# A change to a kernel

A Trainium2 kernel in Tile. Each change is traced through the code before it is run; then its result is given, and at the end why.

## The inputs

The reference program's inputs, by name, type and shape:

~~~text
L0_attn_x: float32 [4, 2048, 256]
L0_attn_qkv_w: float32 [256, 768]
L0_attn_qkv_b: float32 [768]
L0_attn_out_w: float32 [256, 256]
L0_attn_out_b: float32 [256]
L0_ffn_gate_w: float32 [16, 256]
L0_ffn_gate_bias: float32 [16]
L0_ffn_w1: float32 [16, 192, 256]
L0_ffn_w2: float32 [16, 256, 192]
L0_ffn_w3: float32 [16, 192, 256]
L0_ffn_ws1: float32 [192, 256]
L0_ffn_ws2: float32 [256, 192]
L0_ffn_ws3: float32 [192, 256]
L0_c: float32 [4, 256]
L0_wmod: float32 [256, 1536]
~~~

## The kernel

This version passes the check below. Parts that the changes do not touch are left out, as marked.

~~~python
from contextlib import ExitStack
import concourse.bass as bass
import concourse.tile as tile
from concourse import mybir
from concourse.masks import make_causal_mask, make_identity
from concourse._compat import with_exitstack
F32 = mybir.dt.float32
FR = mybir.dt.float32r
BF = mybir.dt.bfloat16
U32 = mybir.dt.uint32
I32 = mybir.dt.int32
AF = mybir.ActivationFunctionType
ALU = mybir.AluOpType
AX = mybir.AxisListType
P = 128
B, T, D = 4, 2048, 256
H, HD = 16, 16
NG = 4
BT = 512
HB = BT // 2
NQ = T // BT
NB = B * NQ
E, I = 16, 192
EW = 2 * 2 * I + 2 * D
N = B * T
TT = 512
REG = N + TT
NT = (4 * N + E * (TT - 1)) // TT
ROW = D + 4 + 4 + 8
VG = 4 * (HD + 1) + 16
# ... lines 31 to 40 stand in the diff
        if len(self.queue) == 1:
# ... lines 42 to 63 stand in the diff
    ctx: ExitStack,
    tc: tile.TileContext,
    x: bass.AP,
    qkv_w: bass.AP,
    qkv_b: bass.AP,
    out_w: bass.AP,
    out_b: bass.AP,
    gate_w: bass.AP,
    gate_bias: bass.AP,
    w_all: bass.AP,
    c: bass.AP,
    wmod: bass.AP,
    rope: bass.AP,
    before: bass.AP,
    small: bass.AP,
    out: bass.AP,
):
    nc = tc.nc
    PSUM = bass.MemoryType.PSUM
    EN = mybir.EngineType
    const = ctx.enter_context(tc.tile_pool(name="const", bufs=1))
    dram = ctx.enter_context(tc.tile_pool(name="dram", bufs=1, space=bass.MemoryType.DRAM))
    ident = const.tile([P, P], F32, name="ident")
    make_identity(nc, ident)
    mhalf = const.tile([P, 4], F32, name="mhalf")
# ... lines 89 to 99 left out
    befb = const.tile([P, E, E], BF, name="befb")
    nc.vector.tensor_copy(befb, bef)
# ... lines 102 to 104 left out
    earlier = const.tile([P, P], BF, name="earlier")
    nc.gpsimd.memset(earlier, 1.0)
    nc.gpsimd.affine_select(
        out=earlier, in_=earlier, compare_op=ALU.is_gt, fill=0.0, base=0,
        pattern=[[1, P]], channel_multiplier=-1,
    )
    ones = const.tile([P, P], BF, name="ones")
    nc.vector.memset(ones, 1.0)
# ... lines 113 to 133 left out
    def gate(pool, g, name):
        sign = pool.tile(list(g.shape), F32, name=f"sign{name}")
        nc.vector.tensor_scalar(sign, g, 0.0, 2.0, ALU.is_ge, ALU.mult)
# ... lines 137 to 160 left out
        nc.vector.tensor_copy(mod, pm)
        nc.vector.tensor_scalar_add(mod[:, 2:4, :], mod[:, 2:4, :], 1.0)
        rows = mw.tile([B, 4, D], F32, name="rows")
        for m in range(4):
            pr = mp.tile([B, D], F32, name=f"pr{m}")
            for k in range(2):
                nc.tensor.matmul(
                    pr,
                    lhsT=sg[:, k, :],
                    rhs=wm[:, k, (2 + m) * D : (3 + m) * D],
                    start=(k == 0),
                    stop=(k == 1),
                )
            nc.vector.tensor_copy(rows[:, m, :], pr)
        nc.vector.tensor_scalar_add(rows[:, 2, :], rows[:, 2, :], 1.0)
        gate(mw, rows[:, 0, :], "a")
        gate(mw, rows[:, 3, :], "b")
        rowd = dram.tile([B, 4 * D], F32, name="rowd")
        nc.sync.dma_start(rowd, rows.rearrange("b m d -> b (m d)"))
    x1d = [dram.tile([P, 4 * D], F32, name=f"x1d{n}") for n in range(NB)]
    hTd = [dram.tile([P, 2 * BT], F32, name=f"hTd{n}") for n in range(NB)]
    rowx = const.tile([P, NB, 4, 4], U32, name="rowx")
    run = const.tile([P, E], F32, name="run")
    nc.vector.tensor_copy(run, first)
    between = const.tile([1, 1], F32, name="between")
# ... lines 186 to 200 stand in the diff
        return xn
    def transposed(rows, to, pools, psum, tag, evict):
# ... lines 203 to 209 stand in the diff
                    pt[:, t * P : (t + 1) * P], rows[:, t, k * P : (k + 1) * P], ident
                )
            evict(hT[:, k, :], pt, k)
        return hT
# ... lines 214 to 224 stand in the diff
        nc.vector.tensor_add(prs[:, :, 3:5], sg[:, :, 0:2], sg[:, :, 2:4])
# ... lines 226 to 232 stand in the diff
            own = v.unsqueeze(3).to_broadcast(full)
# ... lines 234 to 256 stand in the diff
        rg = yield from ranks(gs, 4, None)
        am = tp.tile([P, 4, E], BF, tag="am", name="am")
        nc.vector.tensor_scalar(
            am.rearrange("p t (g e) -> p (t g) e", e=4),
            rg.rearrange("p t g -> p (t g)").unsqueeze(2).to_broadcast([P, 16, 4]),
            2.0,
# ... lines 263 to 291 stand in the diff
            nc.sync.dma_start(
# ... lines 293 to 313 stand in the diff
                nc.tensor.matmul(
                    lg[:, t, :],
                    lhsT=hT[:, k, t * P : (t + 1) * P],
                    rhs=gwT[:, k, :],
                    start=(k == 0),
# ... lines 319 to 341 stand in the diff
            sel,
            re.unsqueeze(2).to_broadcast(full),
            iota[:, :4].unsqueeze(1).unsqueeze(3).to_broadcast(full),
# ... lines 345 to 357 stand in the diff
                got = tp.tile([P, 4, 4], F32, tag="got", name="got", bufs=1)
                nc.vector.tensor_reduce(got, each, AX.X, ALU.add)
                nc.vector.tensor_copy(rowx[:, n], got)
            else:
                nc.vector.tensor_reduce(to, each, AX.X, ALU.add)
# ... lines 363 to 371 stand in the diff
                    in_=row[:, t, :],
                    in_offset=None,
                )
# ... lines 375 to 382 stand in the diff
    with ExitStack() as actx:
        acst = actx.enter_context(tc.tile_pool(name="acst", bufs=1))
        kvp = actx.enter_context(tc.tile_pool(name="kv", bufs=3))
        xp = actx.enter_context(tc.tile_pool(name="xa", bufs=1))
        tp = actx.enter_context(tc.tile_pool(name="ta", bufs=2))
        ep = actx.enter_context(tc.tile_pool(name="ea", bufs=4))
        psp = actx.enter_context(tc.tile_pool(name="ps", bufs=3, space=PSUM))
        pop = actx.enter_context(tc.tile_pool(name="po", bufs=1, space=PSUM))
        wps = actx.enter_context(tc.tile_pool(name="wps", bufs=1, space=PSUM))
        actx.enter_context(tc.manual_schedule(engines={EN.PE, EN.Activation, EN.DVE, EN.Pool}))
        idb = acst.tile([P, P], BF, name="idb")
        nc.vector.tensor_copy(idb, ident)
        mask = acst.tile([P, 4, P], BF, name="mask")
        make_causal_mask(nc, mask[:, 0, :], NEG)
        for t in range(1, 4):
            nc.vector.tensor_copy(mask[:, t, :], mask[:, 0, :])
        pick = acst.tile([P, P], FR, name="pick")
        nc.vector.memset(pick.bitcast(F32), 0.0)
        for j in range(4):
            nc.vector.memset(pick[32 * j : 32 * j + 2, :].bitcast(F32), 1.0)
        wqkv = acst.tile([P, 2, 3 * D], F32, name="wqkv")
        nc.sync.dma_start(wqkv, qkv_w.rearrange("(k p) n -> p k n", p=P))
        bqkv = acst.tile([P, 3 * D], F32, name="bqkv")
        nc.sync.dma_start(bqkv, qkv_b.partition_broadcast(P))
        wo = acst.tile([P, 2, D], F32, name="wo")
        nc.sync.dma_start(wo, out_w)
        ob = acst.tile([P, D], F32, name="ob")
        nc.sync.dma_start(ob, out_b.partition_broadcast(P))
        rp = acst.tile([P, T // P, 2, 2, HD // 2], F32, name="rp")
        nc.sync.dma_start(rp, rope)
        mparts, mbs = [], []
        for n in range(2):
            t_ = acst.tile([P, 4, 4, 2 + NQ], F32, name=f"mparts{n}")
            nc.gpsimd.memset(t_, NEG)
            mparts.append(t_)
            t_ = acst.tile([P, 4, P], FR, name=f"mb{n}")
            nc.gpsimd.memset(t_.bitcast(F32), 0.0)
            mbs.append(t_)
        va_new = acst.tile([P, NG, 4, VG], F32, name="va")
        vh = va_new[:, :, :, : 4 * (HD + 1)].rearrange("p g t (h e) -> p g t h e", e=HD + 1)
        nc.gpsimd.memset(va_new, 0.0)
        for g in range(NG):
# ... lines 425 to 437 stand in the diff
                    pt,
                    AF.Identity,
                    bias=mod[:, k, b : b + 1],
                    scale=mod[:, 2 + k, b : b + 1],
                )
            hT = yield from transposed(xn, "hT", tp, wps, "w", evict)
            rest = None
            def lower(cols, whole, high, low):
                nc.gpsimd.tensor_tensor(
                    low[:, :, cols], whole, high[:, :, cols].bitcast(F32), ALU.subtract
                )
            def store(half, high, low):
                for c_ in range(4):
                    to = (qd, kd)[c_ // 2][n].rearrange("(h part d) t -> part h d t", part=4, d=HD)
                    to = to[:, 8 * (c_ % 2) : 8 * (c_ % 2) + 8]
                    for part in range(4):
                        of = (high, low, *((high, low) if c_ < 2 else (low, high)))[part]
                        nc.sync.dma_start(
                            to[part][:, :, half * HB : (half + 1) * HB], of[:, c_, :].bitcast(F32)
# ... lines 457 to 463 stand in the diff
                        pq, lhsT=lT[k], rhs=wqkv[:, k, : 2 * D], start=(k == 0), stop=(k == 1)
# ... lines 465 to 476 stand in the diff
                        pv, lhsT=lT[k], rhs=wqkv[:, k, 2 * D :], start=(k == 0), stop=(k == 1)
                    )
                nc.vector.tensor_add(
                    vh[:, :, t, :, 1:],
                    pv.rearrange("p (g h e) -> p g h e", g=NG, e=HD),
                    bqkv[:, 2 * D :].rearrange("p (g h e) -> p g h e", g=NG, e=HD),
                )
                parts = qk.rearrange("p (h e two) -> p h e two", e=HD // 2, two=2)
# ... lines 485 to 491 stand in the diff
                        parts[:, :, :, s].unsqueeze(2).to_broadcast(full),
                        rp[:, qb * 4 + t, s].unsqueeze(1).to_broadcast(full),
                        ALU.mult,
# ... lines 495 to 504 stand in the diff
                        pt[:, c_, :],
                        xr[:, 8 * c_ : 8 * c_ + 8, :].rearrange("p h d -> p (h d)"),
                        ident,
                    )
                if t % 2 == 0:
                    high = tp.tile([P, 4, HB], FR, tag="high", name="high", bufs=1)
                    low = tp.tile([P, 4, HB], FR, tag="low", name="low", bufs=1)
                cols = slice(t % 2 * P, (t % 2 + 1) * P)
                nc.scalar.copy(high[:, :, cols], pt)
# ... lines 514 to 522 stand in the diff
        units = [[(n, g)] for n in range(NQ) for g in range(NG)]
        for n in range(NQ, NB, NQ):
            for pair in ((1, 2), (0, 3)):
                units += [[(n + k, g) for k in pair] for g in range(NG)]
        def pairs(rows, g):
            return rows[2 * g * P : (2 * g + 2) * P, :].rearrange("(q p) t -> p q t", p=P)
        def load(u):
            qt = kvp.tile([P, 2, 2, BT], FR, tag="qt", name="qt")
            for k, (n, g) in enumerate(units[u]):
                nc.sync.dma_start(qt[:, k].bitcast(F32), pairs(qd[n], g))
                qts[n, g] = qt[:, k]
            b, qb = divmod(n, NQ)
            kt = kvp.tile([P, 2, T], FR, tag="kt", name="kt")
            va = kvp.tile([P, T // P, VG], F32, tag="vg", name="vg")
            for kb in range(qb + 1):
                m = b * NQ + kb
                nc.sync.dma_start(
                    kt[:, :, kb * BT : (kb + 1) * BT].bitcast(F32), pairs(kd[m], g)
                )
                nc.sync.dma_start(va[:, 4 * kb : 4 * kb + 4, :], vd[m][:, g])
            for n, g in units[u]:
                kts[n, g], vas[n, g] = kt, va
        mts, turns = {}, []
        def row_max(n, g):
            qb = n % NQ
            qt, kt = qts[n, g], kts[n, g]
            turn_ = len(turns) % 2
            turns.append((n, g))
            parts = mparts[turn_]
            for q in range(2):
                def scores(ps, t, key, width, to, start=True, stop=True):
                    for half in range(2):
                        rows = slice(64 * half, 64 * half + 64)
                        nc.tensor.matmul(
                            ps[:, half, to : to + width],
                            lhsT=qt[rows, q, t * P : (t + 1) * P],
                            rhs=kt[rows, q, key : key + width],
                            start=start,
                            stop=stop,
                            skip_group_check=True,
                        )
                def best(ps, to, width):
                    nc.vector.tensor_reduce(to, ps[:, :, :width], AX.X, ALU.max)
# ... lines 566 to 576 stand in the diff
                        ps[:, half, :],
                        lhsT=idb,
                        rhs=mask.rearrange("p t k -> p (t k)"),
                        start=True,
                        stop=False,
                        skip_group_check=True,
                    )
                for t in range(4):
                    scores(ps, t, qb * BT + t * P, P, t * P, start=False, stop=(t == 3))
                nc.vector.tensor_reduce(
                    mine[:, :, :, 0],
                    ps.rearrange("p h (t k) -> p h t k", k=P),
                    AX.X,
# ... lines 590 to 600 stand in the diff
                parts[:, :, :, : 2 + qb],
                AX.X,
                ALU.max,
# ... lines 604 to 616 stand in the diff
            mt = tp.tile([P, BT], FR, tag="mt", name="mt", bufs=3)
            nc.scalar.copy(mt, pm)
            mts[n, g] = mt
        def max_pieces(unit):
# ... lines 621 to 627 stand in the diff
                atoks[n] = tp.tile([P, 4, D], F32, tag="atok", name="atok")
            pt = wps.tile([P, 4, P], F32, tag="w", name="pot")
            for t in range(4):
                nc.tensor.transpose(pt[:, t, :], osb[:, t * P : (t + 1) * P], ident)
            each = pt.rearrange("p t (j e) -> p t j e", e=32)
            rl = tp.tile([P, 4, 4], F32, tag="rl", name="rl")
            nc.vector.reciprocal(rl, each[:, :, :, 0])
            nc.vector.tensor_tensor(
                atoks[n][:, :, 64 * g : 64 * g + 64].rearrange("p t (j e) -> p t j e", e=HD),
                each[:, :, :, 1 : HD + 1],
                rl.unsqueeze(3).to_broadcast([P, 4, 4, HD]),
                ALU.mult,
            )
            if g == NG - 1:
                ends.add(finish(n))
# ... lines 643 to 649 stand in the diff
                garow = garow.rearrange("p h a e -> p (h a e)")[:, :D]
                nc.sync.dma_start(garow, rowd[b, :D].partition_broadcast(P))
                wog = tp.tile([P, 2, D], F32, tag="wog", name="wog", bufs=1)
                nc.gpsimd.tensor_tensor(
                    wog, wo, garow.unsqueeze(1).to_broadcast([P, 2, D]), ALU.mult
                )
                obg = tp.tile([P, D], F32, tag="obg", name="obg", bufs=1)
                nc.gpsimd.tensor_tensor(obg, ob, garow, ALU.mult)
                gates["rows"] = (wog, obg)
# ... lines 659 to 677 stand in the diff
                    for k in range(2):
                        nc.tensor.matmul(
                            ps[:, t, :],
                            lhsT=aT[:, k, at : at + P],
                            rhs=wog[:, k, :],
                            start=(k == 0),
                            stop=(k == 1),
                        )
# ... lines 686 to 693 stand in the diff
        ahead.pulled = 0
        load(0)
        load(1)
        maxes.add(row_max(*units[0][0]))
        maxes.drain()
        after_max.drain()
        for n in range(1, NQ):
            ahead.add(prologue(n))
        for n in range(NQ, NB, NQ):
            for k in (1, 2, 0, 3):
                ahead.add(prologue(n + k))
        need, starts = [], [0]
        order = [n for n in range(1, NQ)]
        order += [n + k for n in range(NQ, NB, NQ) for k in (1, 2, 0, 3)]
        for u, unit in enumerate(units):
            b, qb = divmod(unit[-1][0], NQ)
            blocks = [b * NQ + k for k in range(qb + 1)]
            need.append(max([order.index(n) + 1 for n in blocks if n] + [0]))
            starts.append(starts[-1] + sum(4 * (n % NQ + 1) for n, g in unit))
        marks = [(0, 0)]
        for u in range(len(units)):
            step = starts[u - 1] - (starts[u - 1] - starts[u - 2]) // 3 if u > 1 else 0
            if need[u] > marks[-1][1]:
                marks.append((step, need[u]))
        def due(at):
            for (a0, v0), (a1, v1) in zip(marks, marks[1:]):
                if at <= a1:
                    return int(-(-PIECES * (v0 + (v1 - v0) * (at - a0) / (a1 - a0)) // 1))
            return PIECES * marks[-1][1]
        def weigh(step):
            n, g, k_, nkt, off, es, va = step
            if k_ == 0:
                pos_[0] = pop.tile([P, BT], F32, tag="po", name="po")
            po = pos_[0]
            for j in range(4):
                nc.tensor.matmul(
                    po[32 * j : 32 * j + 32, off:],
                    lhsT=va[:, k_, j * (HD + 1) : j * (HD + 1) + 32],
                    rhs=es[j // 2][:, j % 2, off:],
                    start=(k_ == 0),
                    stop=(k_ == nkt - 1),
                )
            if k_ == nkt - 1:
                osb = tp.tile([P, BT], F32, tag="osb", name="osb", bufs=1)
# ... lines 738 to 744 stand in the diff
            for n, g in unit:
                first_ = 4 * (n % NQ)
                steps_ += [
                    (n, g, k_, first_ + 4, max(0, k_ - first_) * P) for k_ in range(first_ + 4)
                ]
            share = [2.0 - st_[4] / BT for st_ in steps_[: len(steps_) - 2]]
            left = 0
            if u + 1 < len(units):
                left = max_pieces(units[u + 1])
                for n, g in units[u + 1]:
                    maxes.add(row_max(n, g))
            drawn = 0
# ... lines 757 to 764 stand in the diff
                        after_max.pull(1)
                    qt, kt, va, mt = (of.pop((n, g)) for of in (qts, kts, vas, mts))
                if s_ == len(steps_) - len(steps_) // 3 and u + 2 < len(units):
                    ahead.pull(need[u + 2] * PIECES - ahead.pulled)
                    load(u + 2)
                es = [ep.tile([P, 2, BT], F32, tag="e", name="e") for q in range(2)]
                sts = [psp.tile([P, 2, BT], F32, tag="s", name="st") for q in range(2)]
                for q in range(2):
                    for h_ in range(2):
                        rows = slice(64 * h_ + 32 * q, 64 * h_ + 32 * q + 32)
                        nc.tensor.matmul(
                            sts[q][:, h_, off:], lhsT=pick[rows, :], rhs=mt[rows, off:],
                            start=True, stop=False,
                        )
                for q in range(2):
                    for h_ in range(2):
                        rows = slice(64 * h_, 64 * h_ + 64)
                        nc.tensor.matmul(
                            sts[q][:, h_, off:],
                            lhsT=kt[rows, q, k_ * P : (k_ + 1) * P],
                            rhs=qt[rows, q, off:],
                            start=False,
                            stop=True,
                        )
                for q in range(2):
                    nc.scalar.activation(
                        es[q][:, :, off:], sts[q][:, :, off:], AF.Exp, scale=SCALE
                    )
                    if k_ >= nkt - 4:
                        nc.gpsimd.affine_select(
                            out=es[q][:, :, off : off + P],
                            in_=es[q][:, :, off : off + P],
                            compare_op=ALU.is_ge,
                            fill=0.0,
                            base=0,
                            pattern=[[0, 2], [1, P]],
                            channel_multiplier=-1,
                        )
                draw(sum(share[:s_]) + (share[s_] / 2 if s_ < len(share) else 0))
                if held is not None:
                    weigh(held)
# ... lines 806 to 821 stand in the diff
            rest.drain()
    wp = ctx.enter_context(tc.tile_pool(name="wexp", bufs=4))
    xp = ctx.enter_context(tc.tile_pool(name="xm", bufs=3))
    tp = ctx.enter_context(tc.tile_pool(name="tm", bufs=2))
    hp = ctx.enter_context(tc.tile_pool(name="hm", bufs=3))
    gup = ctx.enter_context(tc.tile_pool(name="gu", bufs=4, space=PSUM))
    yps = ctx.enter_context(tc.tile_pool(name="yps", bufs=1, space=PSUM))
    tps = ctx.enter_context(tc.tile_pool(name="tps", bufs=1, space=PSUM))
    def small_tile(name, shape):
        return tp.tile(shape, F32, name=name, bufs=1)
    nrow = small_tile("nrow", [P, E])
    nc.vector.tensor_sub(nrow, run, first)
    more = small_tile("more", [P, E, E])
    nc.vector.tensor_tensor(
        more,
        nrow.unsqueeze(2).to_broadcast([P, E, E]),
        steps.unsqueeze(1).to_broadcast([P, E, E]),
        ALU.is_gt,
    )
    ntile = small_tile("ntile", [P, E])
    nc.vector.tensor_reduce(ntile, more, AX.X, ALU.add)
    nc.vector.tensor_mul(more, bef, ntile.unsqueeze(1).to_broadcast([P, E, E]))
    upto = small_tile("upto", [P, E])
    nc.vector.tensor_reduce(upto, more, AX.X, ALU.add)
    nc.vector.tensor_add(upto, upto, ntile)
    shift = small_tile("shift", [P, E])
    nc.vector.scalar_tensor_tensor(shift, upto, float(TT), run, ALU.mult, ALU.subtract)
    last = small_tile("last", [P, 1])
    nc.vector.tensor_scalar_add(last, upto[:, E - 1 : E], -1.0)
    at = small_tile("at", [P, 1])
    nc.vector.tensor_tensor(at, last, iota_p, ALU.min)
    past = small_tile("past", [P, E])
    nc.vector.tensor_scalar(past, upto, at, None, ALU.is_le)
    tab = small_tile("tab", [P, 3])
    nc.vector.tensor_reduce(tab[:, 0:1], past, AX.X, ALU.add)
# ... lines 857 to 859 left out
    nc.vector.tensor_scalar(into, shift, -1.0, None, ALU.mult)
    nc.vector.tensor_mul(into, into, mine)
    nc.vector.tensor_reduce(tab[:, 1:2], into, AX.X, ALU.add)
    nc.vector.scalar_tensor_tensor(tab[:, 1:2], at, float(TT), tab[:, 1:2], ALU.mult, ALU.add)
    real = small_tile("real", [P, 1])
    nc.vector.tensor_tensor(real, last, iota_p, ALU.is_ge)
    nc.vector.tensor_scalar(tab[:, 2:3], tab[:, 0:1], 5.0, real, ALU.add, ALU.mult)
# ... lines 867 to 886 left out
    def load(i):
# ... lines 888 to 896 left out
        issued.append(d_)
# ... lines 898 to 923 left out
    def silu_mul(to, g, u):
        nc.scalar.activation(to, g, AF.Sigmoid)
        nc.vector.tensor_mul(to, to, g)
        nc.vector.tensor_mul(to, to, u)
# ... lines 928 to 932 left out
    def inner_b(wt, xT):
        gu = gate_up(wt, xT, 2 * P)
        hb = hp.tile([P, TT // 2], F32, tag="hb", name="hb")
        for half in range(2):
            cols = slice(half * TT // 2, (half + 1) * TT // 2)
            silu_mul(hb[64 * half : 64 * half + 64, :], gu[:64, cols], gu[64:, cols])
        return hb
    def outer(wt, ha, hb):
        pss = [yps.tile([P, 2, D], F32, tag=f"y{half}", name=f"y{half}") for half in range(2)]
        for half in range(2):
            for t in range(2):
                at_ = (2 * half + t) * P
                nc.tensor.matmul(
# ... lines 946 to 950 left out
                    skip_group_check=True,
                )
        for t in range(2):
            for half in range(2):
                rows = slice(64 * half, 64 * half + 64)
                nc.tensor.matmul(
# ... lines 957 to 961 left out
                    skip_group_check=True,
                )
        return pss
    def give(i, ha, hb):
        xt = xts.pop(i)
        full = [P, TT // P, 4]
        picked = []
        for k, of in enumerate(
            (xt[:, :, D + 4 : D + 8], iota[:, 1:5].unsqueeze(1).to_broadcast(full))
        ):
            each = tp.tile(full, F32, tag=f"is{k}", name=f"is{k}")
            nc.vector.scalar_tensor_tensor(
                each, xt[:, :, D : D + 4], whose[:, i : i + 1], of, ALU.is_equal, ALU.mult
            )
            got = tp.tile([P, TT // P], F32, tag=f"of{k}", name=f"of{k}")
            nc.vector.tensor_reduce(got, each, AX.X, ALU.add)
            picked.append(got)
        w, slot = picked
        to = tp.tile([P, TT // P], U32, tag="to", name="to")
# ... lines 981 to 985 left out
        nc.vector.scalar_tensor_tensor(there, slot, 0.0, there, ALU.is_gt, ALU.mult)
        nc.vector.scalar_tensor_tensor(to, there, float(i * TT), aside, ALU.add, ALU.add)
        yt = hp.tile([P, TT // P, D], F32, tag="yt", name="yt")
        pss = outer(wts_[i], ha, hb)
        for t in range(TT // P):
# ... lines 991 to 993 left out
            else:
                nc.vector.tensor_scalar(yt[:, t, :], ps, w[:, t : t + 1], None, ALU.mult)
        for t in range(TT // P):
            s_ = nc.gpsimd.indirect_dma_start(
                out=yd[:, :],
                out_offset=bass.IndirectOffsetOnAxis(ap=to[:, t : t + 1], axis=0),
# ... lines 1000 to 1006 left out
    held = None
    with tc.manual_schedule(engines={EN.PE}):
        turn(0)
        for i in range(NT + 1):
# ... lines 1011 to 1014 left out
            if held is not None:
# ... lines 1016 to 1024 left out
    for n in range(NB):
# ... lines 1026 to 1028 left out
        hT = xp.tile([P, 2, BT], F32, tag="hTs", name="hTs")
# ... lines 1030 to 1033 left out
        nc.sync.dma_start(
            yg.rearrange("p t j d -> p t (j d)"),
            yd[4 * n * BT : 4 * (n + 1) * BT, :].rearrange("(t p j) d -> p t (j d)", p=P, j=4),
# ... lines 1037 to 1041 left out
        nc.gpsimd.tensor_tensor(acc, yg[:, :, 0], yg[:, :, 1], ALU.add)
        for half in range(2):
            rows = slice(2 * half, 2 * half + 2)
            nc.vector.tensor_add(acc[:, rows], acc[:, rows], pss[half])
        nc.vector.tensor_mul(acc, acc, gb.unsqueeze(1).to_broadcast([P, 4, D]))
        nc.gpsimd.tensor_tensor(acc, acc, xb, ALU.add)
        nc.sync.dma_start(out[n * BT : (n + 1) * BT, :].rearrange("(t p) d -> p t d", p=P), acc)
def _rope():
    import numpy as np
    inv = np.float32(1.0) / np.float32(10000.0) ** (
        np.arange(0, HD, 2, dtype=np.float32) / np.float32(HD)
# ... lines 1053 to 1057 left out
    return np.ascontiguousarray(tab.reshape(T // P, P, 2, 2, HD // 2).transpose(1, 0, 2, 3, 4))
def kernel(**inputs):
# ... lines 1060 to 1073 left out
    experts.append(packed(*(v[f"ffn_ws{i}"] for i in (1, 3, 2))))
    before = np.tril(np.ones((E, E), np.float32), -1)
# ... lines 1076 to 1094 left out
    args = [
        nc.dram_tensor(k, a.shape, mybir.dt.from_np(a.dtype), kind="ExternalInput").ap()
        for k, a in arrays.items()
    ]
    args.append(nc.dram_tensor("out", (B * T, D), F32, kind="ExternalOutput").ap())
# ... lines 1100 to 1103 left out
~~~

## The check

Each version is built for the chip and then run in the instruction-level simulator with its race detector on. The run must end, and the outputs must be finite and agree with the reference within bounds. A version can fail by a data race, a semaphore race, a deadlock, NaN or inf, wrong values, a read of memory that it has not written, or a refusal by the build. The simulator fills memory that was never written with NaN and refuses most reads of bytes that still belong to an earlier tile. Tile gives a tile its slot at its first write; tiles of one tag take their slots in the order in which the code first writes them, while other ready work may be reordered; a deadlock over slots is found when the kernel is built.

## Change 1, to the kernel above

~~~diff
--- before.py
+++ after.py
@@ -31,10 +31,26 @@
 SCALE = HD**-0.5
 EPS = 1e-5
 NEG = -1e30
+class Budget:
+    def __init__(self):
+        self.bank, self.vector, self.pool = 1, 0.0, 0.0
+    def step(self, vector, pool):
+        self.bank = 1
+        self.vector = min(self.vector + vector, 2.0)
+        self.pool = min(self.pool + pool, 2.5)
+    def has(self, need):
+        bank, vector, pool = need
+        return bank <= self.bank and (not vector or self.vector > 0) and (not pool or self.pool > 0)
+    def take(self, need):
+        bank, vector, pool = need
+        self.bank -= bank
+        self.vector -= vector
+        self.pool -= pool
 class Background:
-    def __init__(self):
+    def __init__(self, budget):
         self.queue = []
-        self.bank = 0
+        self.budget = budget
+        self.need = (0, 0, 0)
         self.pulled = 0
     def add(self, gen):
         self.queue.append(gen)
@@ -42,22 +58,23 @@
             self.ready()
     def ready(self):
         if self.queue:
-            self.bank = next(self.queue[0])
-    def pull(self, n=1, banks=99):
-        used = 0
-        while n > 0 and self.queue and used + self.bank <= banks:
-            used += self.bank
+            self.need = next(self.queue[0])
+    def pull(self, n=1):
+        while n > 0 and self.queue:
+            self.budget.take(self.need)
             n -= 1
             self.pulled += 1
             try:
-                self.bank = next(self.queue[0])
+                self.need = next(self.queue[0])
             except StopIteration:
                 self.queue.pop(0)
-                self.bank = 0
                 self.ready()
-        return used
-    def drain(self, to=0):
-        while len(self.queue) > to:
+    def fill(self, n=99):
+        while n > 0 and self.queue and self.budget.has(self.need):
+            self.pull(1)
+            n -= 1
+    def drain(self):
+        while self.queue:
             self.pull(1)
 @with_exitstack
 def adaln_attention_moe(
@@ -186,15 +203,18 @@
     def normalise(xb, pools, xn):
         mv = pools.tile([P, 4, 2], F32, tag="mv", name="mv")
         for t in range(4):
+            yield 0, 0.6, 0
             st = pools.tile([P, 6], F32, tag="bst", name="bst")
             nc.vector.bn_stats(st, xb[:, t, :])
             nc.vector.bn_aggr(mv[:, t, :], st)
-        yield 0
+        yield 0, 0.2, 1.0
         rs = pools.tile([P, 4], F32, tag="rs", name="rs")
         nc.vector.tensor_scalar_add(rs, mv[:, :, 1], EPS)
         nc.gpsimd.tensor_tensor(rs, rs, mhalf, ALU.pow)
-        yield 0
+        yield 0, 0, 0
         for t in range(4):
+            if t % 2 == 0:
+                yield 0, 0.9, 0
             nc.vector.tensor_scalar(
                 xn[:, t, :], xb[:, t, :], mv[:, t, 0:1], rs[:, t : t + 1], ALU.subtract, ALU.mult
             )
@@ -203,7 +223,7 @@
         hT = pools.tile([P, 2, BT], F32, tag=to, name=to, bufs=1)
         for k in range(2):
             if k:
-                yield 1
+                yield 1, 0, 0
             pt = psum.tile([P, BT], F32, tag=tag, name="pt")
             for t in range(4):
                 nc.tensor.transpose(
@@ -214,11 +234,12 @@
     def route(lg, tp):
         sc = tp.tile([P, 4, E], F32, tag="sc", name="sc")
         nc.scalar.activation(sc, lg, AF.Exp, scale=-1.0)
-        yield 0
+        yield 0, 0.6, 0
         nc.vector.tensor_scalar_add(sc, sc, 1.0)
         nc.vector.reciprocal(sc, sc)
         sb = tp.tile([P, 4, E], F32, tag="sb", name="sb")
         nc.vector.tensor_add(sb, sc, gbias.unsqueeze(1).to_broadcast([P, 4, E]))
+        yield 0, 0.9, 0
         sg = sb.rearrange("p t (g e) -> p (t g) e", e=4)
         prs = tp.tile([P, 16, 6], F32, tag="prs", name="prs", bufs=1)
         nc.vector.tensor_add(prs[:, :, 0:3], sg[:, :, 0:3], sg[:, :, 1:4])
@@ -226,7 +247,7 @@
         nc.vector.tensor_add(prs[:, :, 5:6], sg[:, :, 0:1], sg[:, :, 3:4])
         gs = tp.tile([P, 4, 4], F32, tag="gs", name="gs")
         nc.vector.tensor_reduce(gs.rearrange("p t g -> p (t g)"), prs, AX.X, ALU.max)
-        yield 0
+        yield 0, 0.8, 0
         def ranks(v, k, allowed):
             full = [P, 4, k, k]
             other = v.unsqueeze(2).to_broadcast(full)
@@ -234,23 +255,21 @@
             eng = nc.gpsimd if k == E else nc.vector
             gt = tp.tile(full, BF, tag=f"gt{k}", name=f"gt{k}", bufs=1)
             nc.vector.tensor_tensor(gt, other, own, ALU.is_gt)
+            if k == E:
+                yield 0, 1.2, 0
             eq = tp.tile(full, BF, tag=f"eq{k}", name=f"eq{k}", bufs=1)
             nc.vector.tensor_tensor(eq, other, own, ALU.is_equal)
-            if k == E:
-                yield 0
-            eng.tensor_tensor(
-                eq, eq, befb[:, :k, :k].unsqueeze(1).to_broadcast(full), ALU.mult
-            )
-            if k == E:
-                yield 0
-            eng.tensor_tensor(gt, gt, eq, ALU.add)
-            if k == E:
-                yield 0
+            with_ = befb[:, :k, :k].unsqueeze(1).to_broadcast(full)
+            todo = [(eq, eq, with_, ALU.mult), (gt, gt, eq, ALU.add)]
             if allowed is not None:
-                eng.tensor_tensor(gt, gt, allowed.unsqueeze(2).to_broadcast(full), ALU.mult)
-            if k == E:
-                yield 0
-                yield 0
+                todo.append((gt, gt, allowed.unsqueeze(2).to_broadcast(full), ALU.mult))
+            for out, in0, in1, op in todo:
+                for t in (slice(0, 2), slice(2, 4)) if k == E else (slice(0, 4),):
+                    if k == E:
+                        yield 0, 0, 1.1
+                    eng.tensor_tensor(out[:, t], in0[:, t], in1[:, t], op)
+            yield 0, 0, 0
+            yield 0, 1.2 if k == E else 0.6, 0
             rk = tp.tile([P, 4, k], F32, tag=f"rk{k}", name=f"rk{k}")
             nc.vector.tensor_reduce(rk, gt, AX.X, ALU.add)
             return rk
@@ -263,29 +282,27 @@
             None,
             ALU.is_lt,
         )
-        yield 0
+        yield 0, 1.2, 0
         re = yield from ranks(sb, E, am)
-        yield 0
+        yield 0, 0.7, 0
         ch = tp.tile([P, 4, E], F32, tag="ch", name="ch")
         nc.vector.scalar_tensor_tensor(ch, re, 4.0, am, ALU.is_lt, ALU.mult)
         w = tp.tile([P, 4, E], F32, tag="w", name="w")
         nc.vector.tensor_mul(w, ch, sc)
         den = tp.tile([P, 4], F32, tag="den", name="den")
         nc.vector.tensor_reduce(den, w, AX.X, ALU.add)
+        yield 0, 0.9, 0
         nc.vector.tensor_scalar_add(den, den, 1e-20)
         nc.vector.reciprocal(den, den)
         nc.vector.tensor_mul(w, w, den.unsqueeze(2).to_broadcast([P, 4, E]))
         nc.vector.tensor_scalar_mul(w, w, 2.5)
-        yield 0
         return re, ch, w
     modbs = [None, None]
     def send(n, xp, tp, psum, tag):
-        yield 0
+        yield 0, 0, 0
         row = xp.tile([P, 4, ROW], F32, tag="xs", name="row")
         xb = row[:, :, :D]
         nc.sync.dma_start(xb, x1d[n].rearrange("p (t d) -> p t d", d=D))
-        for _ in range(3):
-            yield 0
         if modbs[1] != n // NQ:
             modbs[1] = n // NQ
             modb = tp.tile([P, 2, D], F32, tag="modb", name="modb", bufs=1)
@@ -293,21 +310,23 @@
                 modb.rearrange("p m d -> p (m d)"), rowd[n // NQ, D : 3 * D].partition_broadcast(P)
             )
             modbs[0] = modb
+        for _ in range(3):
+            yield 0, 0, 0
         h = yield from normalise(xb, tp, xb)
-        yield 0
         for m, op in ((1, ALU.mult), (0, ALU.add)):
             for t in (slice(0, 2), slice(2, 4)):
+                yield 0, 0, 1.3
                 nc.gpsimd.tensor_tensor(
                     h[:, t], h[:, t], modbs[0][:, m, :].unsqueeze(1).to_broadcast([P, 2, D]), op
                 )
-                yield 0
-        yield 1
+        yield 0, 0, 0
+        yield 1, 0, 0
         def evict(to, pt, k):
             nc.scalar.copy(to, pt)
         hT = yield from transposed(h, "hT2", tp, psum, tag, evict)
         nc.sync.dma_start(hTd[n], hT.rearrange("p k t -> p (k t)"))
-        yield 0
-        yield 1
+        yield 0, 0, 0
+        yield 1, 0, 0
         lg = psum.tile([P, 4, E], F32, tag=tag, name="lg")
         for t in range(4):
             for k in range(2):
@@ -319,23 +338,31 @@
                     stop=(k == 1),
                 )
         re, ch, w = yield from route(lg, tp)
+        yield 0, 0.2, 0
         chb = tp.tile([P, 4, E], BF, tag="chb", name="chb")
         nc.vector.tensor_copy(chb, ch)
-        yield 0
-        yield 1
-        pk = psum.tile([P, 2, 4, E], F32, tag=tag, name="pk")
-        for k, m in enumerate((earlier, ones)):
-            nc.tensor.matmul(
-                pk[:, k].rearrange("p t e -> p (t e)"),
-                lhsT=m,
-                rhs=chb.rearrange("p t e -> p (t e)"),
-                start=True,
-                stop=True,
-            )
+        yield 0, 0, 0
+        yield 1, 0.5, 0
+        pk = psum.tile([P, 5, E], F32, tag=tag, name="pk")
+        flat = chb.rearrange("p t e -> p (t e)")
+        to = pk.rearrange("p t e -> p (t e)")
+        nc.tensor.matmul(
+            to[:, : 4 * E], lhsT=earlier, rhs=flat, start=True, stop=False, skip_group_check=True
+        )
+        for t in range(1, 5):
+            for at, width in (((t, 5 - t),) if t < 4 else ((4, 1),)):
+                nc.tensor.matmul(
+                    to[:, at * E : (at + width) * E],
+                    lhsT=ones,
+                    rhs=flat[:, : width * E],
+                    start=False,
+                    stop=(t == 4),
+                    skip_group_check=True,
+                )
         pos = tp.tile([P, 4, E], F32, tag="pos", name="pos")
-        for t in range(4):
-            nc.vector.tensor_add(pos[:, t, :], pk[:, 0, t, :], run)
-            nc.vector.tensor_add(run, run, pk[:, 1, t, :])
+        nc.vector.tensor_add(pos, pk[:, :4, :], run.unsqueeze(1).to_broadcast([P, 4, E]))
+        nc.vector.tensor_add(run, run, pk[:, 4, :])
+        yield 0, 0.9, 0
         full = [P, 4, 4, E]
         sel = tp.tile(full, F32, tag="sel", name="sel", bufs=1)
         nc.vector.tensor_tensor(
@@ -345,13 +372,13 @@
             ALU.is_equal,
         )
         nc.vector.tensor_mul(sel, sel, ch.unsqueeze(2).to_broadcast(full))
-        yield 0
         iotas = iota.unsqueeze(1).unsqueeze(2).to_broadcast(full)
         for of, to in (
             (pos.unsqueeze(2).to_broadcast(full), None),
             (w.unsqueeze(2).to_broadcast(full), row[:, :, D + 4 : D + 8]),
             (iotas, row[:, :, D : D + 4]),
         ):
+            yield 0, 1.0, 0
             each = tp.tile(full, F32, tag="each", name="each", bufs=1)
             nc.vector.tensor_mul(each, sel, of)
             if to is None:
@@ -363,9 +390,10 @@
         nc.vector.tensor_scalar_add(
             row[:, :, D + 8 :], four.unsqueeze(2).to_broadcast([P, 4, 8]), 4.0 * n * BT
         )
-        yield 0
+        yield 0, 0, 0
         for t in range(4):
             for j in range(4):
+                yield 0, 0, 1.1
                 s_ = nc.gpsimd.indirect_dma_start(
                     out=xs[:, :],
                     out_offset=bass.IndirectOffsetOnAxis(ap=rowx[:, n, t, j : j + 1], axis=0),
@@ -375,8 +403,6 @@
                 tc.declare_no_dep(s_.ins, group="rows", reason="rows are distinct")
                 tc.add_to_no_dep_group("rows", s_.ins)
                 nc.gpsimd.memset(between, 0.0)
-                if (t, j) != (3, 3):
-                    yield 0
     qd = [dram.tile([2 * NG * P, BT], F32, name=f"qd{n}") for n in range(NB)]
     kd = [dram.tile([2 * NG * P, BT], F32, name=f"kd{n}") for n in range(NB)]
     vd = [dram.tile([P, NG, 4, VG], F32, name=f"vd{n}") for n in range(NB)]
@@ -425,13 +451,13 @@
             nc.gpsimd.memset(vh[:, g, :, :, 0:1], 1.0)
         def prologue(n):
             b, qb = divmod(n, NQ)
-            yield 0
+            yield 0, 0, 0
             xb = xp.tile([P, 4, D], F32, tag="xp", name="xb")
             nc.sync.dma_start(xb, x[n * BT : (n + 1) * BT, :].rearrange("(t p) d -> p t d", p=P))
             for _ in range(3):
-                yield 0
+                yield 0, 0, 0
             xn = yield from normalise(xb, tp, xb)
-            yield 1
+            yield 1, 0, 0
             def evict(to, pt, k):
                 nc.scalar.activation(
                     to,
@@ -457,7 +483,7 @@
                         )
             for t in range(4):
                 lT = [hT[:, k, t * P : (t + 1) * P] for k in range(2)]
-                yield 1
+                yield 1, 0.7, 0
                 pq = wps.tile([P, BT], F32, tag="w", name="pq")
                 for k in range(2):
                     nc.tensor.matmul(
@@ -465,12 +491,12 @@
                     )
                 qk = tp.tile([P, 2 * D], F32, tag="qk", name="qk", bufs=1)
                 nc.vector.tensor_add(qk, pq, bqkv[:, : 2 * D])
-                yield 0
+                yield 0, 0, 1.3 if rest is not None else 0
                 if rest is not None:
                     lower(*rest)
                     if t == 2:
                         store(0, *rest[2:])
-                yield 1
+                yield 1, 0.4, 0
                 pv = wps.tile([P, D], F32, tag="w", name="pv")
                 for k in range(2):
                     nc.tensor.matmul(
@@ -485,7 +511,7 @@
                 full = [P, 2 * H, 2, HD // 2]
                 prod = []
                 for s in range(2):
-                    yield 0
+                    yield 0, 0, 1.3
                     r_ = tp.tile(full, F32, tag=f"r{s}", name=f"r{s}", bufs=1)
                     nc.gpsimd.tensor_tensor(
                         r_,
@@ -495,10 +521,10 @@
                     )
                     prod.append(r_.rearrange("p h a e -> p h (a e)"))
                 xr = prod[0]
-                yield 0
+                yield 0, 0, 1.3
                 nc.gpsimd.tensor_tensor(xr, xr, prod[1], ALU.add)
-                yield 0
-                yield 1
+                yield 0, 0, 0
+                yield 1, 0, 0
                 pt = wps.tile([P, 4, P], F32, tag="w", name="ptq")
                 for c_ in range(4):
                     nc.tensor.transpose(
@@ -514,9 +540,9 @@
                 whole = tp.tile([P, 4, P], F32, tag="whole", name="whole", bufs=1)
                 nc.scalar.copy(whole, pt)
                 rest = (cols, whole, high, low)
-            yield 0
+            yield 0, 0, 1.3
             lower(*rest)
-            yield 0
+            yield 0, 0, 0
             store(1, *rest[2:])
             nc.sync.dma_start(vd[n], va_new)
         qts, kts, vas = {}, {}, {}
@@ -566,11 +592,11 @@
                 mine = parts[:, 2 * q : 2 * q + 2]
                 for kb in range(qb):
                     for t in range(4):
-                        yield 0
+                        yield 0, 1.15, 0
                         ps = psp.tile([P, 2, BT], F32, tag="s", name="ps")
                         scores(ps, t, kb * BT, BT, 0)
                         best(ps, mine[:, :, t, 2 + kb], BT)
-                yield 0
+                yield 0, 1.15, 0
                 ps = psp.tile([P, 2, BT], F32, tag="s", name="ps")
                 for half in range(2):
                     nc.tensor.matmul(
@@ -590,11 +616,11 @@
                     ALU.max,
                 )
                 for t in range(1, 4):
-                    yield 0
+                    yield 0, 0.15 + 0.27 * t, 0
                     ps = psp.tile([P, 2, BT], F32, tag="s", name="ps")
                     scores(ps, t, qb * BT, t * P, 0)
                     best(ps, mine[:, :, t, 1], t * P)
-            yield 0
+            yield 0, 0.8, 0
             negm = tp.tile([P, 2, 2, 4], F32, tag="negm", name="negm")
             nc.vector.tensor_reduce(
                 negm.rearrange("p q h t -> p (q h) t"),
@@ -604,13 +630,12 @@
                 negate=True,
             )
             mb = mbs[turn_].rearrange("p t (h q e) -> p q h t e", h=2, q=2)
-            for q in range(2):
-                nc.vector.tensor_copy(mb[:, q, :, :, 0], negm[:, q])
-                nc.vector.tensor_sub(mb[:, q, :, :, 1], negm[:, q], mb[:, q, :, :, 0].bitcast(F32))
+            nc.vector.tensor_copy(mb[:, :, :, :, 0], negm)
+            nc.vector.tensor_sub(mb[:, :, :, :, 1], negm, mb[:, :, :, :, 0].bitcast(F32))
             after_max.add(max_rows(n, g, mbs[turn_]))
         def max_rows(n, g, mb):
-            yield 0
-            yield 1
+            yield 0, 0, 0
+            yield 1, 0, 0
             pm = wps.tile([P, BT], F32, tag="w", name="pmx")
             for t in range(4):
                 nc.tensor.transpose(pm[:, t * P : (t + 1) * P], mb[:, t, :].bitcast(F32), ident)
@@ -621,7 +646,7 @@
             return sum(8 * (n % NQ + 1) + 1 for n, g in unit)
         atoks = {}
         def divided(n, g, osb):
-            yield 1
+            yield 1, 0.7, 0
             if g == 0:
                 while len(atoks) > 1:
                     ends.pull(1)
@@ -643,7 +668,7 @@
         gates = {}
         def finish(n):
             b = n // NQ
-            yield 0
+            yield 0, 0, 0
             if gates.get("batch") != b:
                 gates["batch"] = b
                 garow = tp.tile([P, 2 * H, 2, HD // 2], F32, tag="r1", name="garow", bufs=1)
@@ -659,19 +684,19 @@
             wog, obg = gates["rows"]
             xb = xp.tile([P, 4, D], F32, tag="xf", name="xb")
             nc.sync.dma_start(xb, x[n * BT : (n + 1) * BT, :].rearrange("(t p) d -> p t d", p=P))
-            yield 1
+            yield 1, 0, 0
             def evict(to, pt, k):
                 nc.scalar.copy(to, pt)
             aT = yield from transposed(atoks[n], "aT", tp, wps, "w", evict)
             atoks.pop(n)
             halves = (slice(0, 2), slice(2, 4))
             for t in halves:
-                yield 0
+                yield 0, 0, 1.3
                 nc.gpsimd.tensor_tensor(
                     xb[:, t], xb[:, t], obg.unsqueeze(1).to_broadcast([P, 2, D]), ALU.add
                 )
             for t2 in range(2):
-                yield 1
+                yield 1, 0.7, 0
                 ps = wps.tile([P, 2, D], F32, tag="w", name="pj")
                 for t in range(2):
                     at = (2 * t2 + t) * P
@@ -686,8 +711,8 @@
                 nc.vector.tensor_add(xb[:, halves[t2]], xb[:, halves[t2]], ps)
             nc.sync.dma_start(x1d[n], xb.rearrange("p t d -> p (t d)"))
             after.add(send(n, xp, tp, wps, "w"))
-        ahead, maxes, after_max = Background(), Background(), Background()
-        over, ends, after = Background(), Background(), Background()
+        budget = Budget()
+        ahead, maxes, after_max, over, ends, after = (Background(budget) for _ in range(6))
         ahead.add(prologue(0))
         ahead.drain()
         PIECES = ahead.pulled
@@ -738,7 +763,7 @@
                 nc.scalar.copy(osb, po)
                 over.add(divided(n, g, osb))
         pos_ = [None]
-        at = owed = 0
+        at = 0
         held = None
         for u, unit in enumerate(units):
             steps_ = []
@@ -757,8 +782,9 @@
             def draw(upto):
                 nonlocal drawn
                 want = min(left, -(-left * upto // sum(share)))
-                maxes.pull(int(want - drawn))
-                drawn = max(drawn, int(want))
+                n = min(int(want - drawn), 1 if want - drawn < 3 else 2)
+                maxes.pull(n)
+                drawn += n
             for s_, (n, g, k_, nkt, off) in enumerate(steps_):
                 if k_ == 0:
                     while (n, g) not in mts:
@@ -806,16 +832,15 @@
                 draw(sum(share[: s_ + 1]))
                 held = (n, g, k_, nkt, off, es, va)
                 at += 1
-                banks = 1
-                banks -= over.pull(1, banks)
-                banks -= after_max.pull(1, banks)
-                banks -= ends.pull(2, banks)
-                behind = due(at) - ahead.pulled
-                banks -= ahead.pull(behind, banks + (behind > 4))
-                owed = min(owed + 1.4, 4) if after.queue else 0
-                had = after.pulled
-                after.pull(int(owed), max(banks, 0))
-                owed -= after.pulled - had
+                part = (BT - off) / BT
+                budget.step(1.6 + 2.2 * part, (1.6 if k_ < nkt - 4 else 0.8) + 2.2 * part)
+                over.fill(1)
+                after_max.fill(1)
+                ends.fill(2)
+                if due(at) > ahead.pulled + 8:
+                    ahead.pull(due(at) - ahead.pulled - 8)
+                ahead.fill(due(at) - ahead.pulled)
+                after.fill(3)
             maxes.drain()
         weigh(held)
         for rest in (over, ends, after):
~~~

### Trace

1. Hunks in order.
 - `Budget` and `Background`: pieces now carry (bank, vector, pool) needs. `pull` always runs and charges, while `fill` runs only if `has` agrees.
 - `normalise`, `transposed`, `route`, `ranks`: yields re-priced and moved. `gt16`/`eq16` work is cut into two t halves.
 - `send`: `pk` becomes [P,5,E] in one PSUM bank with an accumulating chain. `pos` and `run` are each one add. The yield places change.
 - `prologue`: yields priced only.
 - `row_max`: yields priced, and the `mb` copies merged over q.
 - `max_rows`, `divided`, `finish`: yields priced, no buffer changed.
 - `draw`: at most two pieces per call.
 - Step tail: `over`, `after_max`, `ends`, `ahead` and `after` go through `fill`. The `ahead` queue is forced when more than 8 behind.

2. Does the `pk` chain give the same numbers? The first matmul has `start=True` and writes columns 0..63 (4*16). Then t=1 writes 16..79 from `flat[:, :64]`, t=2 writes 32..79 from 48 columns, t=3 writes 48..79 from 32, and t=4 writes 64..79 from 16. Block 2 gets earlier·ch2 + ones·(ch1+ch0), and block 4 gets ones·(ch3+ch2+ch1+ch0). Block 4 was never written before t=1. The Trainium skill's PSUM page says a `first_mm` matmul clears bits over the whole bank, and a later one without it overwrites where the bit is clear and adds where it is set, element by element. So columns 64..79 are overwritten and 16..63 accumulate. `pos` is added before `run` changes, on one engine. Size is 80*4 = 320 bytes, inside a bank. Each Vector add has one PSUM input. This closes.

3. Do the `ranks` halves keep order? `todo` runs eq*=with_ on both halves, then gt+=eq on both, then gt*=allowed. For k=4 there is one slice(0,4). `out` is local to `ranks`. All slices are on dim 1 of a [P,4,k,k] view. This closes.

4. Merged `mb` writes: `mb` is a p q h t e view and `negm` is [P,2,2,4], so `mb[:, :, :, :, 0]` matches its shape. The subtraction reads what the copy wrote. The values are as before.

5. Does any piece leave the single `wps` bank live across a yield? `lg` is read by the Exp before `route`'s first yield. `pk` is read by both adds before `yield 0, 0.9, 0`. `pq`, `pv`, `ptq`, `pmx`, `pot` and `pj` are each consumed within their piece. This closes.

6. Piece counts. `normalise` now yields 4+1+1+2 = 8 instead of 2, so a prologue has 1+3+8+1+1+4*8+2 = 48. `PIECES = ahead.pulled` measures it, so `due` follows. `max_pieces` gives 8(qb+1)+1, and `row_max` still yields 4(qb+1) per q plus one. These agree.

7. Which queue work has a hard latest time? `osb = tp.tile([P, BT], F32, tag="osb", name="osb", bufs=1)` is written by `nc.scalar.copy(osb, po)` at the last k_ of each (n, g). Its only readers are the transposes in `divided`, which sits in `over`. Previously `over.pull(1, banks)` with banks = 1 emitted it in the same step. Now `over.fill(1)` needs `has((1, 0.7, 0))`, meaning bank ≥ 1 and `self.vector > 0`. `budget.step` has just set bank to 1, so the question is vector alone.

8. Vector value on entering the loop. `Budget()` starts at 0.0, and the setup uses `ahead.drain()`, `maxes.drain()` and `after_max.drain()`, which all go through `pull` and so through `budget.take`.
 - `prologue(0)`: normalise 4*0.6 + 0.2 + 2*0.9 = 4.4; pq 4*0.7 = 2.8; pv 4*0.4 = 1.6; total 8.8.
 - `row_max(0,0)`, qb=0: per q 1.15 + 0.42 + 0.69 + 0.96 = 3.22; two of them plus 0.8 is 7.24.
 - Vector = -16.04. The line `ahead.pulled = 0` resets only the count. `step` clamps only from above with `min`. `budget` is a name new in the diff, so no unchanged line resets it.

9. Unit u=0, (0,0): four steps, off 0, 128, 256, 384, part 1, .75, .5, .25. Credits 1.6+2.2*part are 3.8, 3.25, 2.7, 2.15, sum 11.9. Next unit (0,1) has left = 9 and share = [2.0, 1.75], sum 3.75. Draws: want 3 takes 2, want 5 takes 2, want 7 takes 2, want 9 takes 2, then 1. All nine are drawn by s_=2 and cost 7.24. End of u=0: -16.04 + 11.9 - 7.24 = -11.38, before any charge from `ahead`, which can only lower it.

10. Unit u=1, (0,1). At s_=0, `weigh(held)` runs the last step of (0,0), copies into the first `osb` and adds `divided(0,0)`. Vector after each `step`, leaving `ahead` out:
 - s0: -11.38 - 3.22 + 3.8 = -10.80
 - s1: -10.80 - 3.22 + 3.25 = -10.77
 - s2: -10.77 - 0.8 + 2.7 = -8.87
 - s3: -8.87 + 2.15 = -6.72

 `has` is false at all four, so `divided(0,0)` is not emitted. Is `over` pulled anywhere else? The unit head pulls `after_max`, `divided` pulls `ends`, and the only other use is the final `rest.drain()`. No line forces `over`.

11. Unit u=2, s_=0: `weigh(held)` for the last step of (0,1) writes a second `osb` on ScalarE. The tag has one slot, still owed to the transposes of `divided(0,0)`, which come later in the code. `manual_schedule` covers PE, Activation, DVE and Pool, so their order is the written one. In u=2 vector rises by only 4.66 before `ahead`, to at best -2.06 at its end, so the transposes come after u=2's steps.
 What stands ahead of them on PE? At u=2 s_=1, `weigh` with k_ == 0 takes a new `po` (pool `po`, bufs=1), whose slot is freed only by that same ScalarE copy. So the copy waits for the transposes of the first `osb`, those stand behind the `po` matmul on PE, and that matmul waits for the copy. The exps behind the copy are blocked too. This is a closed cycle.

12. Remaining places. `garow` shares tag `r1` (bufs=1) with the prologue. If `finish` changes batch between the r1 write and the following add on Pool, a second cycle would form. Whether that meets depends on interleaving, and the same exposure existed before. `mt` has 3 slots and `after_max` needs no vector, so it still moves. `draw` is capped, but `maxes.drain()` closes each unit.

13. The PSUM chain, the halves and the merged copies hold. The starvation of `over` is fixed by arithmetic at build time and does not depend on timing: the debt of 16.04 outlasts the first two units, and the one-slot `osb` is reused before its reader is emitted. The forecast is a deadlock over slots, found when the kernel is built; the `r1` case is only possible.

Verdict before the run: it deadlocks (chance of passing: 5 in 100).

### Result

The version deadlocked.

~~~text
DeadlockException: Deadlock detected!
Tile xb_2770 (needed by I-2771, InstDMACopy from kernel.py::686) is waiting for a slot of tag 'xf' of pool 'xa' (bufs=1); all of that tag's slots are held by xb_2174.
Tile modb_10163 (needed by I-10164, InstDMACopy from kernel.py::309) is waiting for a slot of tag 'modb' (without tag= or offset=, a tile's tag is its name) of pool 'ta' (bufs=1); all of that tag's slots are held by modb_2776.
Tile xb_2306 (needed by I-2307, InstDMACopy from kernel.py::456) is waiting for a slot of tag 'xp' of pool 'xa' (bufs=1); all of that tag's slots are held by xb_1165.
Tile kt_1289 (needed by I-1291, InstDMACopy from kernel.py::565) is waiting for a slot of tag 'kt' (without tag= or offset=, a tile's tag is its name) of pool 'kv' (bufs=3); all of that tag's slots are held by kt_1132, kt_681, kt_884.
Tile osb_960 (needed by I-961, InstTensorCopy from kernel.py::763) is waiting for a slot of tag 'osb' (without tag= or offset=, a tile's tag is its name) of pool 'ta' (bufs=1); all of that tag's slots are held by osb_757.
Tile vg_1290 (needed by I-1292, InstDMACopy from kernel.py::568) is waiting for a slot of tag 'vg' (without tag= or offset=, a tile's tag is its name) of pool 'kv' (bufs=3); all of that tag's slots are held by vg_1133, vg_682, vg_885.
Tile pq_979 (needed by I-980, InstMatmult from kernel.py::489) is waiting for a slot of tag 'w' of pool 'wps' (bufs=1); all of that tag's slots are held by ptq_971.
If the tiles on a line above must be live at the same time, raise bufs= for their tag or give some of them another tag.
  line 1125, in kernel: with tile.TileContext(nc) as tc:
~~~

## Trying a fix

Steps 8 to 11 found it: the setup debt starves `over`, so osb_960 waits on osb_757, whose transposes are not yet written. The printed xf, modb, xp, kt, vg and w waits fit work queued behind it. `weigh` must emit them first. Step 12's `garow` on `r1` is mended too.

~~~diff
--- before.py
+++ after.py
@@ -672,5 +672,5 @@
             if gates.get("batch") != b:
                 gates["batch"] = b
-                garow = tp.tile([P, 2 * H, 2, HD // 2], F32, tag="r1", name="garow", bufs=1)
+                garow = tp.tile([P, 4, 4, E], F32, tag="each", name="garow", bufs=1)
                 garow = garow.rearrange("p h a e -> p (h a e)")[:, :D]
                 nc.sync.dma_start(garow, rowd[b, :D].partition_broadcast(P))
@@ -760,4 +760,5 @@
                 )
             if k_ == nkt - 1:
+                over.drain()
                 osb = tp.tile([P, BT], F32, tag="osb", name="osb", bufs=1)
                 nc.scalar.copy(osb, po)
~~~

Whatever the budget, `divided` is now written before the next `osb` copy. `garow` needs D = 256 floats, exactly 4*4*16, and every `each` tile is written and read inside one piece, so that slot is never owed across a yield and no space is added. The forced piece can overdraw the bank, which `step` restores. The remaining risk is another slot, or a wrong value, that this deadlock hid in the new interleaving. Chance of passing: 85 in 100.

The patched version passed the check.

The run confirms that both edits together end the deadlock; neither ran alone, so the `garow` line is unproven, and nothing ran on a chip. The patch cures the fault. It gives up the budget's hold on `divided` at that point, and `garow` now shares a slot with `send`'s `each`. The setup debt stays; clearing it after the drains was not run.

## Why change 1 failed

The rule comes from the code and the message: with one slot under a manual order, the next tile's writer waits for the old tile's readers, so nothing that stands ahead of those readers on their engine may wait, directly or through other work, for that writer. Writing the readers before that writer keeps this, provided that the other slots are reused in that order too. Here they were left until after it, with work ahead of them on PE that waits for it. Before the change, `over.pull(1, banks)` with `banks = 1` came first in the step tail. It wrote `divided` in the step that queued it, long before the next `osb` copy, and no vector price could hold it back. `over.drain()` before the allocation restores that order whatever the budget holds.

On a chip. The build stops while the instructions are being ordered, so no program exists and nothing reaches a chip.

The trace in hindsight. The forecast was right. Steps 8 to 11 decided it, and they hold. The recounted figures agree: 48 prologue pieces, 16.04 of debt, -11.38 after the first unit, -6.72 after the second and at best -2.06 after the third.

Step 11 closes the cycle through the next `po` matmul. The message shows an earlier stop, `pq_979` behind `ptq_971`, whose readers are ScalarE copies likely behind I-961. That is likely where PE stood; the `po` link is sound but was not needed.

Step 12's `r1` doubt is not settled: the message has no `r1` line, and the old code shared that tag too. The patched version no longer has that exposure, since `garow` is placed on the `each` tag, whose other tiles are written and read within one piece. Whether that edit was needed was not run.

To carry over. When a fixed pull of queued work becomes conditional on a budget, compute the budget after the setup drains. For each tile whose reader sits in that queue, find the writer that takes its slot again, which with `bufs=1` is the next tile's. Check that the reader is written before that writer under the manual order, or that nothing ahead of the reader waits, directly or through other work, for that writer.
